# Slot sharing for the staged second-layer weight quarter in a two-layer GNN kernel with Winograd products

A Trainium2 kernel in Tile, reviewed for correctness before it was run.

## The reference

~~~python
import numpy as np
import jax
import jax.numpy as jnp
def _softmax(x, axis=-1):
    return jax.nn.softmax(x, axis=axis)
def _gelu(x):
    return jax.nn.gelu(x, approximate=True)
def _silu(x):
    return jax.nn.silu(x)
def _sigmoid(x):
    return jax.nn.sigmoid(x)
def _layernorm(x, axis=-1, eps=1e-5):
    m = jnp.mean(x, axis=axis, keepdims=True)
    v = jnp.var(x, axis=axis, keepdims=True)
    return (x - m) / jnp.sqrt(v + eps)
def _scatter_add(tgt, idx, src, axis=0):
    return tgt.at[idx].add(src)
def _segment_sum(src, seg, n):
    return jax.ops.segment_sum(src, seg, n)
kernel_name = 'mk_adj_preln_d2_adj_512_bb5bd6'
def setup_inputs(seed: int = 0):
    np.random.seed(seed)
    _w = jnp.asarray
    def _rec_inputs():
        import jax
        import jax.numpy as jnp
        _gk = jax.random.key(seed)
        x = 7.22e-05 + 1 * jax.random.normal(jax.random.fold_in(_gk, 1), (64, 256, 512), jnp.float32)
        _w = (1.0 + jnp.arange(256, dtype=jnp.float32)) ** -0.5
        _w = _w / _w.mean()
        _pij = jnp.clip(0.0625 * _w[:, None] * _w[None, :], 0.0, 1.0)
        _a = jax.random.uniform(jax.random.fold_in(_gk, 2), (64, 256, 256)) < _pij
        _a = jnp.logical_or(_a, jnp.swapaxes(_a, -1, -2))
        _a = jnp.logical_or(_a, jnp.eye(256, dtype=bool))
        _af = _a.astype(jnp.float32)
        _af = _af * jax.random.uniform(jax.random.fold_in(_gk, 3), (64, 256, 256), jnp.float32, 0.05, 1)
        adj = _af
        return x, adj
    x, adj = _rec_inputs()
    def _L0_gnn_setup():
        import jax, jax.numpy as jnp
        import numpy as np
        B, N, D = (8, 2048, 512)
        key = jax.random.key(seed)
        ks = jax.random.split(key, 8)
        scale = 0.5 / np.sqrt(D)
        x = jax.random.normal(ks[0], (B, N, D), dtype=jnp.float32)
        adj = jax.random.uniform(ks[1], (B, N, N), dtype=jnp.float32)
        Wq_w = jax.random.normal(ks[2], (D, D), dtype=jnp.float32) * scale
        Wk_w = jax.random.normal(ks[3], (D, D), dtype=jnp.float32) * scale
        Wv_w = jax.random.normal(ks[4], (D, D), dtype=jnp.float32) * scale
        Wq_b = jnp.zeros((D,), dtype=jnp.float32)
        Wk_b = jnp.zeros((D,), dtype=jnp.float32)
        Wv_b = jnp.zeros((D,), dtype=jnp.float32)
        return {'x': x, 'adj': adj, 'Wq_w': Wq_w, 'Wq_b': Wq_b, 'Wk_w': Wk_w, 'Wk_b': Wk_b, 'Wv_w': Wv_w, 'Wv_b': Wv_b}
    _L0_gnn_all = _L0_gnn_setup()
    _L0_gnn_in = {k: v for k, v in _L0_gnn_all.items() if k in ('Wq_w', 'Wq_b', 'Wk_w', 'Wk_b', 'Wv_w', 'Wv_b', )}
    del _L0_gnn_all
    def _L1_gnn_setup():
        import jax, jax.numpy as jnp
        import numpy as np
        B, N, F_IN, F_OUT = (8, 2048, 512, 512)
        key = jax.random.key(seed)
        k1, k2, k3, k4 = jax.random.split(key, 4)
        X = jax.random.normal(k1, (B, N, F_IN), dtype=jnp.float32)
        A = jax.random.uniform(k2, (B, N, N), dtype=jnp.float32)
        bound = 1.0 / np.sqrt(F_IN)
        W = jax.random.uniform(k3, (F_IN, F_OUT), dtype=jnp.float32, minval=-bound, maxval=bound)
        b = jax.random.uniform(k4, (F_OUT,), dtype=jnp.float32, minval=-bound, maxval=bound)
        return {'X': X, 'A': A, 'W': W, 'b': b}
    _L1_gnn_all = _L1_gnn_setup()
    _L1_gnn_in = {k: v for k, v in _L1_gnn_all.items() if k in ('W', 'b', )}
    del _L1_gnn_all
    return {
        "x": x,
        "adj": adj,
        "L0_gnn_Wq_w": _L0_gnn_in["Wq_w"],
        "L0_gnn_Wq_b": _L0_gnn_in["Wq_b"],
        "L0_gnn_Wk_w": _L0_gnn_in["Wk_w"],
        "L0_gnn_Wk_b": _L0_gnn_in["Wk_b"],
        "L0_gnn_Wv_w": _L0_gnn_in["Wv_w"],
        "L0_gnn_Wv_b": _L0_gnn_in["Wv_b"],
        "L1_gnn_W": _L1_gnn_in["W"],
        "L1_gnn_b": _L1_gnn_in["b"],
    }
def reference(x, adj, L0_gnn_Wq_w, L0_gnn_Wq_b, L0_gnn_Wk_w, L0_gnn_Wk_b, L0_gnn_Wv_w, L0_gnn_Wv_b, L1_gnn_W, L1_gnn_b):
    import jax
    import jax.numpy as jnp
    def _L0_gnn_ref(x, adj, Wq_w, Wq_b, Wk_w, Wk_b, Wv_w, Wv_b):
        import jax, jax.numpy as jnp
        import numpy as np
        B, N, D = (8, 2048, 512)
        query = jnp.einsum('bnd,od->bno', x, Wq_w) + Wq_b
        keyt = jnp.einsum('bnd,od->bno', x, Wk_w) + Wk_b
        value = jnp.einsum('bnd,od->bno', x, Wv_w) + Wv_b
        weight = jnp.einsum('bqd,bkd->bqk', query, keyt)
        weight = adj * jnp.exp(weight)
        weight = weight / jnp.sum(weight, axis=2, keepdims=True)
        return jnp.einsum('bqk,bkd->bqd', weight, value)
    def _L1_gnn_ref(X, A, W, b):
        import jax, jax.numpy as jnp
        import numpy as np
        B, N, F_IN, F_OUT = (8, 2048, 512, 512)
        A_hat = A + jnp.eye(A.shape[-1], dtype=A.dtype)
        d_inv_sqrt = A_hat.sum(axis=-1) ** (-0.5)
        L = A_hat * d_inv_sqrt[:, :, None] * d_inv_sqrt[:, None, :]
        x = X @ W + b
        return jnp.einsum('bij,bjf->bif', L, x)
    h = jnp.maximum(_layernorm(x, axis=-1), 0.0)
    x = x + _L0_gnn_ref(h, adj, L0_gnn_Wq_w, L0_gnn_Wq_b, L0_gnn_Wk_w, L0_gnn_Wk_b, L0_gnn_Wv_w, L0_gnn_Wv_b)
    h = jnp.maximum(_layernorm(x, axis=-1), 0.0)
    x = x + _L1_gnn_ref(h, adj, L1_gnn_W, L1_gnn_b)
    return x
_drawn_inputs = setup_inputs
def setup_inputs(seed=0):
    import zlib
    import numpy as np
    out = dict(_drawn_inputs(seed))
    spreads = {'L0_gnn_Wq_b': (0.0, 0.1), 'L0_gnn_Wk_b': (0.0, 0.1), 'L0_gnn_Wv_b': (0.0, 0.1)}
    factors = {}
    for name, (base, spread) in spreads.items():
        noise = np.random.default_rng([zlib.crc32(name.encode()), seed]).standard_normal(out[name].shape)
        drawn = base * np.exp(spread * noise) if base else spread * noise
        out[name] = jnp.asarray(drawn.astype(out[name].dtype))
    for name, factor in factors.items():
        out[name] = (out[name] * factor).astype(out[name].dtype)
    return out
~~~

## The kernel before

This version deadlocked:

~~~text
DeadlockException: Deadlock detected!
Tile a_3_776 (needed by I-777, InstDMACopy from kernel.py::57) is waiting for a slot of tag 'a' of pool 'ap' (bufs=3); all of that tag's slots are held by a_0_99, a_1_103, a_2_442.
Tile x_4_1150 (needed by I-1151, InstDMACopy from kernel.py::52) is waiting for a slot of tag 'x' of pool 'xp' (bufs=4); all of that tag's slots are held by x_0_96, x_1_101, x_2_440, x_3_774.
Tile A2_g0_309 (needed by I-319, InstActivation from kernel.py::261) is waiting for a slot of tag 'A2' of pool 'p1' (bufs=1); all of that tag's slots are held by w1_21_85.
Tile pt_wv_2_369 (needed by I-370, InstMatmult from kernel.py::159) is waiting for a slot of tag 'pt' of pool 'ps_t' (bufs=2); all of that tag's slots are held by pt_wv_0_355, pt_wv_1_362.
If the tiles on a line above must be live at the same time, raise bufs= for their tag or give some of them another tag.
  line 565, in kernel: with _tile.TileContext(nc) as tc:
~~~

~~~python
from contextlib import ExitStack
import concourse.bass as bass
import concourse.tile as tile
from concourse import mybir
from concourse.bass import ts
from concourse.masks import make_identity
from concourse._compat import with_exitstack
F32 = mybir.dt.float32
AF = mybir.ActivationFunctionType
ALU = mybir.AluOpType
AX = mybir.AxisListType
@with_exitstack
def kernel_body(
    ctx: ExitStack,
    tc: tile.TileContext,
    x: bass.AP,
    adj: bass.AP,
    wq: bass.AP,
    bq: bass.AP,
    wk: bass.AP,
    bk: bass.AP,
    wv: bass.AP,
    bv: bass.AP,
    w1: bass.AP,
    b1: bass.AP,
    out: bass.AP,
):
    nc = tc.nc
    P = 128
    B, N, D = x.shape
    G = 2
    NP = B // G
    NB = N // P
    TB = G * NB
    NT = G * N
    DC = D // P
    HD = D // 2
    EPS = 1e-5
    A11, A12, A22, S1, S2, S3, S4 = range(7)
    const = ctx.enter_context(tc.tile_pool(name="const", bufs=1))
    xp = ctx.enter_context(tc.tile_pool(name="xp", bufs=4))
    ap = ctx.enter_context(tc.tile_pool(name="ap", bufs=3))
    p1 = ctx.enter_context(tc.tile_pool(name="p1", bufs=1))
    p2 = ctx.enter_context(tc.tile_pool(name="p2", bufs=2))
    sm = ctx.enter_context(tc.tile_pool(name="sm", bufs=4))
    dr = ctx.enter_context(tc.tile_pool(name="dr", bufs=2, space=bass.MemoryType.DRAM))
    ps_t = ctx.enter_context(tc.tile_pool(name="ps_t", bufs=2, space=bass.MemoryType.PSUM))
    ps_m = ctx.enter_context(tc.tile_pool(name="ps_m", bufs=6, space=bass.MemoryType.PSUM))
    x_tiles, a_tiles = {}, {}
    def load_x(p):
        x_tiles[p] = xp.tile([P, TB, D], F32, tag="x", name=f"x_{p}")
        nc.sync.dma_start(
            x_tiles[p], x[G * p : G * p + G].rearrange("g (nb p) d -> p (g nb) d", p=P)
        )
    def load_a(p):
        a_tiles[p] = ap.tile([P, TB, N], F32, tag="a", name=f"a_{p}")
        nc.sync.dma_start(
            a_tiles[p], adj[G * p : G * p + G].rearrange("g (nb p) k -> p (g nb) k", p=P)
        )
    wk_rows = p1.tile([P, DC, D], F32, tag="gT", name="wk_rows")
    wq_rows = p1.tile([P, DC, D], F32, tag="yS", name="wq_rows")
    wv_rows = p2.tile([P, DC, D], F32, tag="hT", name="wv_rows")
    w1_set = const.tile([P, 7, 2, HD], F32, tag="w1", name="w1_set")
    w1_21 = p1.tile([P, 2, HD], F32, tag="A2", name="w1_21")
    bqT = const.tile([P, DC], F32, tag="bqT", name="bqT")
    bkT = const.tile([P, DC], F32, tag="bkT", name="bkT")
    bv_all = const.tile([P, D], F32, tag="bv", name="bv_all")
    b1_all = const.tile([P, D], F32, tag="b1", name="b1_all")
    nc.gpsimd.dma_start(bqT, bq.rearrange("(c p) -> p c", p=P))
    nc.gpsimd.dma_start(bkT, bk.rearrange("(c p) -> p c", p=P))
    for half in range(2):
        cols = slice(half * HD, (half + 1) * HD)
        nc.sync.dma_start(
            wk_rows[:, :, cols], wk[:, cols].rearrange("(c p) d -> p c d", p=P)
        )
        nc.scalar.dma_start(
            wq_rows[:, :, cols], wq[:, cols].rearrange("(c p) d -> p c d", p=P)
        )
    load_x(0)
    nc.scalar.dma_start(wv_rows, wv.rearrange("(c p) d -> p c d", p=P))
    load_a(0)
    load_x(1)
    load_a(1)
    ident = const.tile([P, P], F32, tag="ident", name="ident")
    make_identity(nc, ident)
    ones_sq = const.tile([P, P], F32, tag="ones_sq", name="ones_sq")
    nc.gpsimd.memset(ones_sq, 1.0)
    minus_half = const.tile([P, TB], F32, tag="mhalf", name="minus_half")
    nc.gpsimd.memset(minus_half, -0.5)
    v = const.tile([P, TB, D + 1], F32, tag="v", name="v")
    nc.gpsimd.memset(v[:, :, HD : HD + 1], 1.0)
    nc.gpsimd.dma_start(bv_all, bv.partition_broadcast(P))
    w1_view = w1.rearrange("(j t p) (i f) -> i j p t f", p=P, t=2, f=HD)
    nc.gpsimd.dma_start(w1_set[:, A11], w1_view[0, 0])
    nc.gpsimd.dma_start(w1_set[:, A12], w1_view[0, 1])
    nc.gpsimd.dma_start(w1_21, w1_view[1, 0])
    nc.gpsimd.dma_start(w1_set[:, A22], w1_view[1, 1])
    nc.gpsimd.dma_start(b1_all, b1.partition_broadcast(P))
    m_set = const.tile([P, 7, 2, HD], F32, tag="m", name="m_set")
    v_set = const.tile([P, 7, 2, HD], F32, tag="wv", name="v_set")
    gb = const.tile([P, DC], F32, tag="gb", name="gb")
    c_all = const.tile([P, D], F32, tag="c", name="c_all")
    s0 = const.tile([P, 1], F32, tag="s0", name="s0")
    sub, add, mult = ALU.subtract, ALU.add, ALU.mult
    def weight_sums(w, w21):
        nc.vector.tensor_tensor(w[:, S1], w21, w[:, A22], add)
        nc.vector.tensor_tensor(w[:, S2], w[:, S1], w[:, A11], sub)
        nc.vector.tensor_tensor(w[:, S3], w[:, A11], w21, sub)
        nc.vector.tensor_tensor(w[:, S4], w[:, A12], w[:, S2], sub)
    def half_of(w, w21, i, j):
        return w21 if (i, j) == (1, 0) else w[:, (A11, A12, None, A22)[2 * i + j]]
    def merge_query_key():
        m21 = p1.tile([P, 2, HD], F32, tag="A1", name="m21")
        for half, dcs in ((0, (0, 1)), (1, (0, 1)), (0, (2, 3)), (1, (2, 3))):
            for dc in dcs:
                pm = ps_m.tile([P, HD], F32, tag="pm", name=f"pm_mT_{dc}_{half}")
                for oc in range(DC):
                    nc.tensor.matmul(
                        pm,
                        wk_rows[:, oc, ts(dc, P)],
                        wq_rows[:, oc, ts(half, HD)],
                        start=oc == 0,
                        stop=oc == DC - 1,
                    )
                nc.scalar.copy(half_of(m_set, m21, half, dc // 2)[:, dc % 2, :], pm)
        weight_sums(m_set, m21)
    def bias_terms():
        pc = ps_m.tile([P, DC + 1], F32, tag="pm", name="pc_gb")
        for dc in range(DC):
            for oc in range(DC):
                nc.tensor.matmul(
                    pc[:, dc : dc + 1],
                    wq_rows[:, oc, ts(dc, P)],
                    bkT[:, oc : oc + 1],
                    start=oc == 0,
                    stop=oc == DC - 1,
                )
        nc.vector.tensor_copy(gb, pc[:, 0:DC])
        bb = const.tile([P, DC], F32, tag="bb", name="bb")
        nc.vector.tensor_tensor(bb, bqT, bkT, mult)
        bs = const.tile([P, 1], F32, tag="bs", name="bs")
        nc.vector.tensor_reduce(bs, bb, AX.X, add)
        pc = ps_m.tile([P, 1], F32, tag="pm", name="pc_s0")
        nc.tensor.matmul(pc, ones_sq, bs, start=True, stop=True)
        nc.vector.tensor_copy(s0, pc)
        bq_sq = p1.tile([P, DC, P], F32, tag="U2", name="bq_sq")
        pc = ps_m.tile([P, D], F32, tag="pm", name="pc_c")
        for oc in range(DC):
            nc.vector.tensor_scalar(bq_sq[:, oc, :], ones_sq, bqT[:, oc : oc + 1], None, mult)
            nc.tensor.matmul(
                pc, bq_sq[:, oc, :], wk_rows[:, oc, :], start=oc == 0, stop=oc == DC - 1
            )
        nc.scalar.copy(c_all, pc)
    def transpose_value_weight():
        v21 = p1.tile([P, 2, HD], F32, tag="U3", name="v21")
        for dc in range(DC):
            pt = ps_t.tile([P, DC, P], F32, tag="pt", name=f"pt_wv_{dc}")
            for oc in range(DC):
                nc.tensor.transpose(pt[:, oc, :], wv_rows[:, oc, ts(dc, P)], ident)
            flat = pt.rearrange("p c o -> p (c o)")
            for half in range(2):
                nc.vector.tensor_copy(
                    half_of(v_set, v21, half, dc // 2)[:, dc % 2, :], flat[:, ts(half, HD)]
                )
        weight_sums(v_set, v21)
    def inverse_root(src, plus, name):
        s = sm.tile([P, TB], F32, tag="ir_s", name=f"irs_{name}")
        nc.gpsimd.tensor_scalar(s, src, plus, None, add)
        r = sm.tile([P, TB], F32, tag="ir_r", name=f"irr_{name}")
        nc.gpsimd.tensor_tensor(r, s, minus_half, ALU.pow)
        return r
    def scale_offset(p, name, scale=None):
        xt = x_tiles[p]
        mv = sm.tile([P, TB, 2], F32, tag="mv", name=f"mv_{name}")
        for t in range(TB):
            st = sm.tile([P, 6], F32, tag="st", name=f"st_{name}_{t}")
            nc.vector.bn_stats(st, xt[:, t, :])
            nc.vector.bn_aggr(mv[:, t, :], st)
        rd = inverse_root(mv[:, :, 1], EPS, name)
        if scale is not None:
            rs = sm.tile([P, TB], F32, tag="rs", name=f"rs_{name}")
            nc.gpsimd.tensor_tensor(rs, rd, scale, mult)
            rd = rs
        nm = sm.tile([P, TB], F32, tag="nm", name=f"nm_{name}")
        nc.gpsimd.tensor_scalar(nm, mv[:, :, 0], -1.0, None, mult)
        nb = sm.tile([P, TB], F32, tag="nb", name=f"nb_{name}")
        nc.gpsimd.tensor_tensor(nb, nm, rd, mult)
        return rd, nb
    def normed(p, name, rd, nb):
        h = p2.tile([P, TB, D], F32, tag="h", name=f"h_{name}")
        for t in range(TB):
            nc.scalar.activation(
                h[:, t, :],
                x_tiles[p][:, t, :],
                AF.Relu,
                bias=nb[:, t : t + 1],
                scale=rd[:, t : t + 1],
            )
        return h
    def key_terms(p, h):
        acc = sm.tile([P, TB], F32, tag="ka", name=f"ka_{p}")
        scratch = p1.tile([P, D], F32, tag="scratch", name=f"hc_{p}")
        for t in range(TB):
            nc.vector.scalar_tensor_tensor(
                scratch, h[:, t, :], 1.0, c_all, mult, mult, accum_out=acc[:, t : t + 1]
            )
        ks = sm.tile([P, TB], F32, tag="ks", name=f"ks_{p}")
        nc.vector.tensor_scalar(ks, acc, s0[:, 0:1], None, add)
        return ks
    def transposed_features(p, h):
        hT = p2.tile([P, DC, NT], F32, tag="hT", name=f"hT_{p}")
        for t in (0, 1, 2, 3) if p == 0 else (2, 3, 0, 1):
            pt = ps_t.tile([P, DC, P], F32, tag="pt", name=f"pt_h_{p}_{t}")
            for dc in range(DC):
                nc.tensor.transpose(pt[:, dc, :], h[:, t, ts(dc, P)], ident)
            nc.scalar.copy(hT[:, :, ts(t, P)], pt)
        b11, b12 = hT[:, 0:2, 0:N], hT[:, 0:2, N:NT]
        b21, b22 = hT[:, 2:4, 0:N], hT[:, 2:4, N:NT]
        hS = p1.tile([P, 4, 2, N], F32, tag="hS", name=f"hS_{p}")
        t1, t2, t3, t4 = (hS[:, i] for i in range(4))
        eng = nc.vector if p == 0 else nc.gpsimd
        eng.tensor_tensor(t1, b12, b11, sub)
        eng.tensor_tensor(t2, b22, t1, sub)
        eng.tensor_tensor(t3, b22, b12, sub)
        eng.tensor_tensor(t4, b21, t2, sub)
        return hT, (b11, b21, b22, t1, t2, t3, t4)
    def seven_products(name, w, parts, weight_moves, first, u2, c11, u3, c22, c21, c12):
        b11, b21, b22, t1, t2, t3, t4 = parts
        banks = {}
        def product(bank, which, part, start):
            if start:
                banks[bank] = ps_m.tile([P, 2, HD], F32, tag="pm", name=f"pm_{name}_{bank}")
            for r in range(2):
                for dt in range(2):
                    left, right = w[:, which, dt, :], part[:, dt, :]
                    if weight_moves:
                        left, right = right, left
                    nc.tensor.matmul(
                        banks[bank][:, r, :],
                        left[:, ts(r, P)],
                        right,
                        start=start and r == 0 and dt == 0,
                        stop=r == 1 and dt == 1,
                        skip_group_check=True,
                    )
            return banks[bank]
        first(product(0, A11, b11, True))
        u2(product(1, S2, t2, True))
        c11(product(0, A12, b21, False))
        u3(product(1, S3, t3, False))
        c22(product(2, S1, t1, True))
        c21(product(1, A22, t4, False))
        return c12(product(2, S4, b22, False))
    def temp(tag, name):
        return p1.tile([P, 2, HD], F32, tag=tag, name=f"{tag}_{name}")
    def key_side(p, parts, then):
        gT = p1.tile([P, DC, NT], F32, tag="gT", name=f"gT_{p}")
        a1, a2, s2, s3 = (temp(tag, f"g{p}") for tag in ("A1", "A2", "U2", "U3"))
        def biased(dst, pm, half):
            for r in range(2):
                last = nc.scalar.activation(
                    dst[:, r, :],
                    pm[:, r, :],
                    AF.Identity,
                    bias=gb[:, 2 * half + r : 2 * half + r + 1],
                )
            return last
        def first(pm):
            biased(a1, pm, 0)
            last = biased(a2, pm, 1)
            with tc.issue_after(last.ins):
                then()
        def block(i, g):
            return gT[:, 2 * i : 2 * i + 2, ts(g, N)]
        seven_products(
            f"g_{p}",
            m_set,
            parts,
            False,
            first=first,
            u2=lambda pm: nc.vector.tensor_tensor(s2, pm, a1, add),
            c11=lambda pm: biased(block(0, 0), pm, 0),
            u3=lambda pm: nc.vector.tensor_tensor(s3, pm, a2, add),
            c22=lambda pm: nc.vector.tensor_tensor(block(1, 1), pm, s3, add),
            c21=lambda pm: nc.vector.tensor_tensor(block(1, 0), pm, a2, add),
            c12=lambda pm: nc.vector.tensor_tensor(block(0, 1), pm, s2, add),
        )
        return gT
    def values(p, parts, then):
        a1, s2, s3 = (temp(tag, f"v{p}") for tag in ("A1", "U2", "U3"))
        def block(i, g):
            return v[:, 2 * g : 2 * g + 2, i * (HD + 1) : i * (HD + 1) + HD]
        def first(pm):
            last = nc.scalar.copy(a1, pm)
            with tc.issue_after(last.ins):
                then()
        return seven_products(
            f"v_{p}",
            v_set,
            parts,
            True,
            first=first,
            u2=lambda pm: nc.vector.tensor_tensor(s2, pm, a1, add),
            c11=lambda pm: nc.scalar.copy(block(0, 0), pm),
            u3=lambda pm: nc.vector.tensor_tensor(s3, pm, a1, add),
            c22=lambda pm: nc.vector.tensor_tensor(block(1, 1), pm, s3, add),
            c21=lambda pm: nc.vector.tensor_tensor(block(1, 0), pm, a1, add),
            c12=lambda pm: nc.vector.tensor_tensor(block(0, 1), pm, s2, add),
        )
    def transposed_adjacency(p):
        a = a_tiles[p]
        aT = p2.tile([P, TB, N], F32, tag="aT", name=f"aT_{p}")
        for g in range(G):
            pt = ps_t.tile([P, NB, N], F32, tag="pt", name=f"pt_a_{p}_{g}")
            for kb in range(NB):
                for qb in range(NB):
                    nc.tensor.transpose(
                        pt[:, kb, ts(qb, P)], a[:, g * NB + qb, ts(kb, P)], ident
                    )
            nc.scalar.copy(aT[:, g * NB : (g + 1) * NB, :], pt)
        return aT
    def attend(p, hT, gT, ks, aT):
        xt = x_tiles[p]
        wT = p1.tile([P, TB, N], F32, tag="wT", name=f"wT_{p}")
        for g in range(G):
            pm = ps_m.tile([P, NB, N], F32, tag="pm", name=f"pm_s_{p}_{g}")
            for kb in range(NB):
                for oc in range(DC):
                    nc.tensor.matmul(
                        pm[:, kb, :],
                        gT[:, oc, ts(g * NB + kb, P)],
                        hT[:, oc, ts(g, N)],
                        start=oc == 0,
                        stop=oc == DC - 1,
                    )
            rows = slice(g * NB, (g + 1) * NB)
            for kb in range(NB):
                t = g * NB + kb
                nc.scalar.activation(wT[:, t, :], pm[:, kb, :], AF.Exp, bias=ks[:, t : t + 1])
            nc.vector.tensor_tensor(wT[:, rows, :], wT[:, rows, :], aT[:, rows, :], mult)
        for g in range(G):
            for qb in range(NB):
                t = g * NB + qb
                rsum = sm.tile([P, 1], F32, tag="rsum", name=f"rsum_{p}_{t}")
                for half in range(2):
                    width = HD + 1 - half
                    lo = half * (HD + 1)
                    pm = ps_m.tile([P, HD + 1], F32, tag="pm", name=f"pm_o_{p}_{t}_{half}")
                    for kb in range(NB):
                        nc.tensor.matmul(
                            pm[:, 0:width],
                            wT[:, g * NB + kb, ts(qb, P)],
                            v[:, g * NB + kb, lo : lo + width],
                            start=kb == 0,
                            stop=kb == NB - 1,
                        )
                    if half == 0:
                        nc.vector.reciprocal(rsum, pm[:, HD : HD + 1])
                    xh = xt[:, t, ts(half, HD)]
                    nc.vector.scalar_tensor_tensor(xh, pm[:, 0:HD], rsum, xh, mult, add)
    def degrees(p):
        a = a_tiles[p]
        deg = sm.tile([P, TB], F32, tag="deg", name=f"deg_{p}")
        nc.vector.tensor_reduce(deg, a, AX.X, add)
        d = inverse_root(deg, 1.0, f"d{p}")
        flat = dr.tile([NT], F32, tag="drow", name=f"dflat_{p}")
        nc.sync.dma_start(flat.rearrange("(t p) -> p t", p=P), d)
        row = p2.tile([P, NT], F32, tag="drow", name=f"drow_{p}")
        nc.sync.dma_start(row, flat.partition_broadcast(P))
        return d, row
    def weighted_degrees(p, d, row):
        a = a_tiles[p]
        s = sm.tile([P, TB], F32, tag="s", name=f"s_{p}")
        scratch = p1.tile([P, D], F32, tag="scratch", name=f"ad_{p}")
        for t in range(TB):
            nc.vector.scalar_tensor_tensor(
                scratch[:, 0:N],
                a[:, t, :],
                1.0,
                row[:, ts(t // NB, N)],
                mult,
                mult,
                accum_out=s[:, t : t + 1],
            )
        nc.vector.tensor_tensor(s, s, d, add)
        ds = sm.tile([P, TB], F32, tag="ds", name=f"ds_{p}")
        nc.vector.tensor_tensor(ds, s, d, mult)
        return ds
    def convolve(p, h, aT, d, ds):
        xt = x_tiles[p]
        for t in range(TB):
            nc.vector.scalar_tensor_tensor(
                xt[:, t, :], b1_all, ds[:, t : t + 1], xt[:, t, :], mult, add
            )
        yS = p1.tile([P, 7, 2, N], F32, tag="yS", name=f"yS_{p}")
        b11, b21, b22, t1, t2, t3, t4 = parts = [yS[:, i] for i in range(7)]
        def aggregate(fh, g):
            pm = ps_m.tile([P, 2, N], F32, tag="pm", name=f"pm_l_{p}_{g}_{fh}")
            for fi in range(2):
                for jb in range(NB):
                    nc.tensor.matmul(
                        pm[:, fi, :],
                        h[:, g * NB + jb, ts(2 * fh + fi, P)],
                        aT[:, g * NB + jb, :],
                        start=jb == 0,
                        stop=jb == NB - 1,
                    )
            return pm
        nc.scalar.copy(b11, aggregate(0, 0))
        pm12 = aggregate(0, 1)
        nc.vector.tensor_tensor(t1, pm12, b11, sub)
        pm22 = aggregate(1, 1)
        nc.scalar.copy(b22, pm22)
        nc.vector.tensor_tensor(t2, pm22, t1, sub)
        nc.vector.tensor_tensor(t3, b22, pm12, sub)
        pm21 = aggregate(1, 0)
        nc.scalar.copy(b21, pm21)
        nc.vector.tensor_tensor(t4, pm21, t2, sub)
        a1, a2, s2, s3 = (temp(tag, f"w{p}") for tag in ("A1", "A2", "U2", "U3"))
        def block(i, g):
            return xt[:, 2 * g : 2 * g + 2, ts(i, HD)]
        def scaled(dst, pm, g, plus=None):
            for r in range(2):
                dr_ = d[:, 2 * g + r : 2 * g + r + 1]
                if plus is None:
                    nc.scalar.mul(dst[:, r, :], pm[:, r, :], dr_)
                else:
                    nc.vector.scalar_tensor_tensor(
                        dst[:, r, :], pm[:, r, :], dr_, plus[:, r, :], mult, add
                    )
        def into(i, g, pm, more=None):
            if more is not None:
                nc.gpsimd.tensor_tensor(block(i, g), block(i, g), more, add)
            if pm is not None:
                scaled(block(i, g), pm, g, block(i, g))
        def first(pm):
            scaled(a1, pm, 1)
            scaled(a2, pm, 0)
            into(1, 0, None, a2)
        def u2(pm):
            scaled(s2, pm, 1, a1)
            into(0, 1, None, s2)
        def c22(pm):
            into(1, 1, pm)
            into(1, 1, None, s3)
        seven_products(
            f"w_{p}",
            w1_set,
            parts,
            True,
            first=first,
            u2=u2,
            c11=lambda pm: into(0, 0, pm),
            u3=lambda pm: scaled(s3, pm, 1, a1),
            c22=c22,
            c21=lambda pm: into(1, 0, pm),
            c12=lambda pm: into(0, 1, pm),
        )
        rows = out[G * p : G * p + G].rearrange("g (nb p) d -> p (g nb) d", p=P)
        if p == NP - 1:
            for g in range(G):
                nc.sync.dma_start(rows[:, 2 * g : 2 * g + 2, :], xt[:, 2 * g : 2 * g + 2, :])
        else:
            nc.sync.dma_start(rows, xt)
    feats, terms, deg, parts, keys, aTs, ds, second = {}, {}, {}, {}, {}, {}, {}, {}
    norms = {}
    def measure(p):
        norms[p] = scale_offset(p, f"a{p}")
        deg[p] = degrees(p)
    def prepare(p):
        feats[p] = normed(p, f"a{p}", *norms[p])
        terms[p] = key_terms(p, feats[p])
    def add_value_bias(p):
        for t in range(TB):
            xh = x_tiles[p][:, t, :]
            nc.gpsimd.tensor_tensor(xh, xh, bv_all, add)
    def turn(p):
        parts[p] = transposed_features(p, feats[p])
        aTs[p] = transposed_adjacency(p)
    def project(p, then_g, then_v):
        keys[p] = key_side(p, parts[p][1], then_g)
        if p == 0:
            transpose_value_weight()
        last = values(p, parts[p][1], then_v)
        with tc.issue_after(last.ins):
            ds[p] = weighted_degrees(p, *deg[p])
        return last.ins
    def first_layer(p):
        attend(p, parts[p][0], keys[p], terms[p], aTs[p])
        for t in range(TB):
            diag = aTs[p][:, t, ts(t % NB, P)]
            last = nc.gpsimd.tensor_tensor(diag, diag, ident, add)
        if p + 1 < NP:
            with tc.issue_after(last.ins):
                add_value_bias(p + 1)
        norms[p] = scale_offset(p, f"b{p}", deg[p][0])
    def second_layer(p):
        convolve(p, second[p], aTs[p], deg[p][0], ds[p])
    def finish_second_norm(p):
        second[p] = normed(p, f"b{p}", *norms[p])
    merge_query_key()
    measure(0)
    prepare(0)
    turn(0)
    bias_terms()
    add_value_bias(0)
    def first_rounds():
        measure(1)
        prepare(1)
        load_x(2)
        load_a(2)
    last = project(0, lambda: None, first_rounds)
    with tc.issue_after(last):
        weight_sums(w1_set, w1_21)
    turn(1)
    for p in range(NP):
        first_layer(p)
        if p + 2 < NP:
            measure(p + 2)
        if p + 1 < NP:
            project(
                p + 1,
                lambda: finish_second_norm(p),
                lambda: prepare(p + 2) if p + 2 < NP else None,
            )
        else:
            finish_second_norm(p)
        if p + 3 < NP:
            load_x(p + 3)
            load_a(p + 3)
        if p == NP - 1:
            second_layer(p - 1)
        if p != NP - 2:
            second_layer(p)
        if p + 2 < NP:
            turn(p + 2)
_INS = [
    "x",
    "adj",
    "L0_gnn_Wq_w",
    "L0_gnn_Wq_b",
    "L0_gnn_Wk_w",
    "L0_gnn_Wk_b",
    "L0_gnn_Wv_w",
    "L0_gnn_Wv_b",
    "L1_gnn_W",
    "L1_gnn_b",
]
_OUTS = [((64, 256, 512), "float32")]
def kernel(**inputs):
    import numpy as _np
    import concourse.bacc as _bacc
    import concourse.tile as _tile
    from concourse import mybir as _mybir
    from concourse.bass_utils import run_bass_kernel_spmd as _run
    nc = _bacc.Bacc("TRN2", target_bir_lowering=False, num_devices=1)
    arrays, args = {}, []
    for name in _INS:
        a = _np.ascontiguousarray(inputs[name])
        arrays[f"in_{name}_dram"] = a
        args.append(nc.dram_tensor(f"in_{name}_dram", a.shape, _mybir.dt.from_np(a.dtype), kind="ExternalInput").ap())
    for i, (shape, dtype) in enumerate(_OUTS):
        dt = _mybir.dt.from_np(_np.dtype(dtype))
        args.append(nc.dram_tensor(f"out_{i}_dram", shape, dt, kind="ExternalOutput").ap())
    with _tile.TileContext(nc) as tc:
        kernel_body(tc, *args)
    r = _run(nc, [arrays], core_ids=[0])
    got = tuple(r.results[0][f"out_{i}_dram"] for i in range(len(_OUTS)))
    return got[0]
~~~

## The change

The kernel runs a pre-norm attention layer and a graph-convolution layer over 64 graphs, two at a time, with the query/key, value and convolution products each done as seven Winograd half-size products. The `w1_21` quarter of the second layer's weight is needed only until the four Winograd sums are formed, so it borrows an existing single-slot buffer rather than taking its own. The change moves that borrow from tag `A2`, which the first key-side product needs early, to tag `wT`, first needed by the attention weights of pair 0. SBUF use stays the same.

~~~diff
--- before.py
+++ after.py
@@ -60,9 +60,9 @@
     wk_rows = p1.tile([P, DC, D], F32, tag="gT", name="wk_rows")
     wq_rows = p1.tile([P, DC, D], F32, tag="yS", name="wq_rows")
     wv_rows = p2.tile([P, DC, D], F32, tag="hT", name="wv_rows")
     w1_set = const.tile([P, 7, 2, HD], F32, tag="w1", name="w1_set")
-    w1_21 = p1.tile([P, 2, HD], F32, tag="A2", name="w1_21")
+    w1_21 = p1.tile([P, 2, HD], F32, tag="wT", name="w1_21")
     bqT = const.tile([P, DC], F32, tag="bqT", name="bqT")
     bkT = const.tile([P, DC], F32, tag="bkT", name="bkT")
     bv_all = const.tile([P, D], F32, tag="bv", name="bv_all")
     b1_all = const.tile([P, D], F32, tag="b1", name="b1_all")
~~~

## The check

The check is the build for the chip, then a run in the instruction-level simulator with its race detector on. The run must end, and the outputs must be finite and agree with the reference within bounds. The ways it can end:

A. it passes
B. a data race: two accesses to the same memory (SBUF, PSUM or DRAM) that nothing orders, a PSUM bank conflict among them
C. a semaphore race: a wait that different increments can meet, or an increment or clear that is not ordered with a wait and can change what the wait sees
D. deadlock or hang: instructions wait on each other for ever, whether the build finds the cycle, the simulator stops, or the run times out
E. NaN or inf turns up in an output or on the way
F. wrong values: finite, but they differ from the reference by more than the check allows
G. a read of memory that was never written or still holds another tile's data, or an access out of bounds
H. the build refuses the kernel: no space, an operand or instruction that the hardware rules do not allow, or a check of the builder such as low-precision accumulation
I. the chip stops the program with an error

## The review, before the run

**The changed tile.** `w1_21` is written by `nc.gpsimd.dma_start(w1_21, w1_view[1, 0])`. It is read only by the S1 and S3 lines of `weight_sums(w1_set, w1_21)`, traced after `project(0, ...)`. Under `A2` it held the single slot that `a2` of `key_side(0)` needed, while its readers were queued behind `values(0)`. That was the cycle.

Under `wT`, the next tile is `wT_0`, first written by the Exp in `attend(0)`. That is traced after the weight sums and after `turn(1)`. The sums wait on `last`, the c12 add of `values(0)`, which touches no `wT` tile. The slot release orders the VectorE reads before the ScalarE write. `A2` now starts with `a2` of `key_side(0)`.

**Other slots, checked in traced order.** The old build stopped early, so later waits were never exercised. If traced order always finds a slot, a scheduler that keeps per-tag order cannot get stuck.
- `a` (3): `load_a(p+3)` follows `project(p+1)`, whose `weighted_degrees` is the last reader of a_{p+1}. Only a_{p+2} is live.
- `x` (4): x_p to x_{p+2} are live at `load_x(p+3)`. x_{p-1} left in the previous trip.
- `h` (2): h_b_p and h_a_{p+2}. The latter ends in `turn(p+2)`, the former in `second_layer(p)`. The last trip holds b30 and b31.
- `aT` (2): `turn(p+2)` follows `second_layer(p)`. The skip at p=30 has no later turn.
- `hT` (2): `wv_rows` ends in `transpose_value_weight`, before hT_1. hT_p ends in `attend(p)`.
- `gT`, `yS`, `hS`, `U2`, `A1` (1 each): lifetimes are consecutive. `wk_rows` ends in `bias_terms`, before gT_0.
- `U3`: s3 of g0, then `v21`, then s3 of v0. The `pt_wv_*` copies waited here only because the key side was stuck.
- `drow` (2): drow_p ends in `project(p)`, before `measure(p+2)`.
- `ir_r` (4) is tightest. d_p, d_{p+1}, a_{p+2} and d_{p+2} are all live after `measure(p+2)`. The root for b_p is already consumed by `rs`, so exactly four slots suffice.

**PSUM.** Two `pt` slots and six `pm` slots fill eight banks, and every tile fits 2 KiB. In `seven_products`, `start` is set only for r=0, dt=0 of a bank's first product. The r=1 half therefore finds clear bits and overwrites. Later products add. This matches the rule in the Trainium skill, "PSUM — Partial Sum Buffer". `pm22` and `pm21` are read by both ScalarE and VectorE, and the framework serialises same-bank accesses. GpSimd touches SBUF only.

**Space.** The pools sum to about 191 KiB per partition, under the roughly 208 KiB usable. `wT` stays 4096 bytes per partition; `w1_21` needs 2048.

**Algebra.** `t4 = b21 - t2` is the negated Winograd term, so c21 correctly adds. U2, U3, c22 and c12 expand correctly. `gb`, `c_all` and `s0` supply all three score bias terms. The value bias goes into x because normalised weights sum to one, and it is added after that pair's first normalisation has been read. In the convolution the `d` scaling, the added diagonal and `ds * b1` match the reference.

**Uninitialised reads.** The ones column of `v` is set and the rest is written before `attend`. `scratch` is never read. Only 256 columns of the half-1 output bank are read.

**Numerics.** Score spread is about 3, so exp stays far from overflow. Each row has a diagonal weight of at least 0.05, so the denominator is positive. Winograd rounding in fp32 is small.

**Least trusted place.** The `wT` hand-over from `w1_21` to `wT_0`, together with the exactly full `ir_r` rotation. Both close by the order above.

A 86%, B 3%, C 1%, D 5%, E 1%, F 2%, G 1%, H 1%, I 0%.

Forecast: A

## The result

The version read memory that it had not written, or went out of bounds.

~~~text
RuntimeError: Attempt to read data for sbuf tensor c_all_125 (id: 26) accessed memory that's uninitialized
~~~

## The repair

A later version passed the same check. Against the failing version:

~~~diff
--- before.py
+++ after.py
@@ -122,7 +122,8 @@
                         start=oc == 0,
                         stop=oc == DC - 1,
                     )
-                nc.scalar.copy(half_of(m_set, m21, half, dc // 2)[:, dc % 2, :], pm)
+                copy = nc.scalar.copy if dc < 2 else nc.vector.tensor_copy
+                copy(half_of(m_set, m21, half, dc // 2)[:, dc % 2, :], pm)
         weight_sums(m_set, m21)
     def bias_terms():
         pc = ps_m.tile([P, DC + 1], F32, tag="pm", name="pc_gb")
@@ -272,7 +273,7 @@
                 then()
         def block(i, g):
             return gT[:, 2 * i : 2 * i + 2, ts(g, N)]
-        seven_products(
+        last = seven_products(
             f"g_{p}",
             m_set,
             parts,
@@ -285,7 +286,7 @@
             c21=lambda pm: nc.vector.tensor_tensor(block(1, 0), pm, a2, add),
             c12=lambda pm: nc.vector.tensor_tensor(block(0, 1), pm, s2, add),
         )
-        return gT
+        return gT, last.ins
     def values(p, parts, then):
         a1, s2, s3 = (temp(tag, f"v{p}") for tag in ("A1", "U2", "U3"))
         def block(i, g):
@@ -357,7 +358,8 @@
                     if half == 0:
                         nc.vector.reciprocal(rsum, pm[:, HD : HD + 1])
                     xh = xt[:, t, ts(half, HD)]
-                    nc.vector.scalar_tensor_tensor(xh, pm[:, 0:HD], rsum, xh, mult, add)
+                    last = nc.vector.scalar_tensor_tensor(xh, pm[:, 0:HD], rsum, xh, mult, add)
+        return last.ins
     def degrees(p):
         a = a_tiles[p]
         deg = sm.tile([P, TB], F32, tag="deg", name=f"deg_{p}")
@@ -469,7 +471,8 @@
         deg[p] = degrees(p)
     def prepare(p):
         feats[p] = normed(p, f"a{p}", *norms[p])
-        terms[p] = key_terms(p, feats[p])
+        if p > 0:
+            terms[p] = key_terms(p, feats[p])
     def add_value_bias(p):
         for t in range(TB):
             xh = x_tiles[p][:, t, :]
@@ -478,15 +481,17 @@
         parts[p] = transposed_features(p, feats[p])
         aTs[p] = transposed_adjacency(p)
     def project(p, then_g, then_v):
-        keys[p] = key_side(p, parts[p][1], then_g)
+        keys[p], last = key_side(p, parts[p][1], then_g)
         if p == 0:
             transpose_value_weight()
+            with tc.issue_after(last):
+                measure(1)
         last = values(p, parts[p][1], then_v)
         with tc.issue_after(last.ins):
             ds[p] = weighted_degrees(p, *deg[p])
         return last.ins
     def first_layer(p):
-        attend(p, parts[p][0], keys[p], terms[p], aTs[p])
+        attended = attend(p, parts[p][0], keys[p], terms[p], aTs[p])
         for t in range(TB):
             diag = aTs[p][:, t, ts(t % NB, P)]
             last = nc.gpsimd.tensor_tensor(diag, diag, ident, add)
@@ -494,6 +499,9 @@
             with tc.issue_after(last.ins):
                 add_value_bias(p + 1)
         norms[p] = scale_offset(p, f"b{p}", deg[p][0])
+        if p + 2 < NP:
+            with tc.issue_after(attended):
+                measure(p + 2)
     def second_layer(p):
         convolve(p, second[p], aTs[p], deg[p][0], ds[p])
     def finish_second_norm(p):
@@ -503,9 +511,9 @@
     prepare(0)
     turn(0)
     bias_terms()
+    terms[0] = key_terms(0, feats[0])
     add_value_bias(0)
     def first_rounds():
-        measure(1)
         prepare(1)
         load_x(2)
         load_a(2)
@@ -515,8 +523,6 @@
     turn(1)
     for p in range(NP):
         first_layer(p)
-        if p + 2 < NP:
-            measure(p + 2)
         if p + 1 < NP:
             project(
                 p + 1,
~~~

## Which parts matter

Each of these was run through the same check:

- only the part of the repair at lines 125 to 125 (from `nc.scalar.copy(half_of(m_set, m21, half, dc // 2)[:, dc % 2, :], pm)`) of the failing version: read memory that it had not written, or went out of bounds, as before
- only the part of the repair at lines 481 to 484 (from `keys[p] = key_side(p, parts[p][1], then_g)`) of the failing version: was refused by the build ("ValueError: too many values to unpack (expected 2) /   line 568, in kernel: kernel_body(tc, *args) /   line 514, in kernel_body: last = project(0, lambda: None, first_rounds)")
- the repair without its part at lines 125 to 125 (from `nc.scalar.copy(half_of(m_set, m21, half, dc // 2)[:, dc % 2, :], pm)`) of the failing version: passed the check
- the repair without its part at lines 275 to 288 (from `seven_products(`) of the failing version: was refused by the build ("ValueError: too many values to unpack (expected 2) /   line 572, in kernel: kernel_body(tc, *args) /   line 520, in kernel_body: last = project(0, lambda: None, first_rounds)")

## Why

The changed line did what it was meant to do. The previous version stopped in the build with the slot deadlock, so it never reached the simulator. This version did reach it, and there a fault appeared that both versions contain.

The fault is the order of the calls in the main sequence: `measure(0)`, `prepare(0)`, `turn(0)`, `bias_terms()`.

1. `prepare(0)` runs `terms[p] = key_terms(p, feats[p])` with p = 0.
2. `key_terms` issues, for t = 0 to 3, `nc.vector.scalar_tensor_tensor(scratch, h[:, t, :], 1.0, c_all, mult, mult, ...)`. Each reads all of `c_all`.
3. It then issues `nc.vector.tensor_scalar(ks, acc, s0[:, 0:1], None, add)`, which reads `s0`.
4. Only after that does `bias_terms()` issue the sole writers: `nc.vector.tensor_copy(s0, pc)` and, as its last line, `nc.scalar.copy(c_all, pc)`.

The framework derives dependencies from the order in which instructions are traced. A read traced before any write has no write of that tile to wait for, and the later write is ordered behind the read instead. So the t = 0 read always meets an unwritten `c_all`, whatever the timing. This matches the message, which names `c_all_125` as uninitialised. `s0` has the same fault, four reads later, and was never reached.

Pairs 1 to 31 are not affected, because their `prepare` is traced after `bias_terms()`. `gb` is safe as well: its first reader is `key_side(0)`, inside `project(0)`.

Two lines of the repair remove the fault. `prepare` gains `if p > 0:` in front of `key_terms`, and `terms[0] = key_terms(0, feats[0])` now stands directly after `bias_terms()`. The reads of `c_all` and `s0` then follow their writes in traced order, so they become true dependencies. `feats[0]` is still live there, and `terms[0]` is first needed in `attend(0)`. This cures the cause: pair 0 now gets its real key bias. It does not merely quiet the checker.

The rest of the repair does not touch the order between `c_all` and its readers:
- The choice between `nc.scalar.copy` and `nc.vector.tensor_copy` in `merge_query_key` only spreads work over engines. Alone it left the outcome as before, and the repair without it passed. It is neither sufficient nor needed.
- The extra returns from `key_side` and `attend`, with `tc.issue_after(...)` around `measure(1)` and `measure(p + 2)`, move later work about. The two runs that split `key_side` from `project` were refused with "too many values to unpack". They show only that those edits belong together.

No run applied the `key_terms` move by itself. By the reading, the smallest repair is those two lines alone (not run). The evidence does not settle whether it passes without the `measure` moves. The reading of the calls gives no reason why it should not.

## On a chip

Yes, by the code: `key_terms(0)` would read whatever the SBUF bytes of `c_all` and `s0` held, and that goes into `ks`, the per-key bias of the Exp in `attend(0)`. A bias that varies by key does not cancel in the row normalisation, so graphs 0 and 1 would come out wrong or non-finite unless those bytes happened to hold the right values. What the bytes would hold is stated by nothing shown.

## The review in hindsight

The review gave G 1% and missed the fault. Two steps went wrong. Under algebra it wrote "`gb`, `c_all` and `s0` supply all three score bias terms", which checks what the values mean and not when they exist. Under uninitialised reads it listed `v`, `scratch` and the half-1 bank, and left out the other `const` tiles that are filled by computation.

It assumed that setup tensors are written before their readers. The main sequence shows otherwise without any run: `prepare(0)` stands two calls above `bias_terms()`, and `key_terms` inside it reads `c_all` and `s0`.

The review used traced order to close every slot question but did not use it for first write against first read. It did note that the old build had stopped early, "so later waits were never exercised". The same holds for every read, since no instruction of the old version had been simulated.

Its account of the `wT` hand-over agrees with the result: the build got through and the run reached the simulator. Its least trusted places were not where the fault lay.

## What to carry to other kernels

When a change clears a build-time deadlock, review the whole kernel as never having been simulated, not only the changed line. For each tile that is computed once and used by many helpers, place its first writer and its first reader in the order of the top-level calls. A framework that takes dependencies from traced order cannot mend a read traced before its only write. Look hardest at the first trip of a prologue, where a helper that is safe on later trips can run ahead of the setup it needs.
